# A change to a kernel

A Trainium2 kernel in raw Bass. Each change is traced through the code before it is run; then its result is given, and at the end why.

## The inputs

From the reference program:

~~~python
kernel_name = 'mk_conv_seq_d1_conv_nchw512_dae8b6'
_drawn_inputs = setup_inputs
def setup_inputs(seed: int = 0):
    np.random.seed(seed)
    _w = jnp.asarray
    def _rec_inputs():
        import jax
        import jax.numpy as jnp
        _gk = jax.random.key(seed)
        x = 7.22e-05 + 1 * jax.random.normal(jax.random.fold_in(_gk, 1), (16, 512, 32, 32), jnp.float32)
        return x
    x = _rec_inputs()
    def _L0_conv_setup():
        import jax, jax.numpy as jnp
        import numpy as np
        N_HEADS = 8
        key = jax.random.key(seed)
        k1, k2, k3 = jax.random.split(key, 3)
        B, C, H, W = (16, 512, 32, 32)
        x = jax.random.normal(k1, (B, C, H, W), dtype=jnp.float32)
        w_qkv = jax.random.normal(k2, (C, 3 * C), dtype=jnp.float32) * C ** (-0.5)
        b_qkv = jnp.zeros((3 * C,), dtype=jnp.float32)
        w_proj = jax.random.normal(k3, (C, C), dtype=jnp.float32) * C ** (-0.5)
        b_proj = jnp.zeros((C,), dtype=jnp.float32)
        return {'x': x, 'w_qkv': w_qkv, 'b_qkv': b_qkv, 'w_proj': w_proj, 'b_proj': b_proj}
    _L0_conv_all = _L0_conv_setup()
    _L0_conv_in = {k: v for k, v in _L0_conv_all.items() if k in ('w_qkv', 'b_qkv', 'w_proj', 'b_proj', )}
    del _L0_conv_all
    return {
        "x": x,
        "L0_conv_w_qkv": _L0_conv_in["w_qkv"],
        "L0_conv_b_qkv": _L0_conv_in["b_qkv"],
        "L0_conv_w_proj": _L0_conv_in["w_proj"],
        "L0_conv_b_proj": _L0_conv_in["b_proj"],
    }
def setup_inputs(seed=0):
    import zlib
    import numpy as np
    out = dict(_drawn_inputs(seed))
    spreads = {'L0_conv_b_qkv': (0.0, 0.1), 'L0_conv_b_proj': (0.0, 0.1)}
    factors = {}
    for name, (base, spread) in spreads.items():
        noise = np.random.default_rng([zlib.crc32(name.encode()), seed]).standard_normal(out[name].shape)
        drawn = base * np.exp(spread * noise) if base else spread * noise
        out[name] = jnp.asarray(drawn.astype(out[name].dtype))
    for name, factor in factors.items():
        out[name] = (out[name] * factor).astype(out[name].dtype)
    return out
~~~

## The kernel

This version passes the check below.

~~~python
import concourse.bass as bass
from concourse import mybir
from contextlib import ExitStack
def attention_kernel(nc, x, w_qkv, b_qkv, w_proj, b_proj, ident, out):
    f32, f32r = mybir.dt.float32, mybir.dt.float32r
    ACT = mybir.ActivationFunctionType
    ALU = mybir.AluOpType
    AXX = mybir.AxisListType.X
    P = 128
    BATCH, C, S = x.shape
    HEADS = 8
    D = C // HEADS
    SCALE = float(D) ** -0.5
    KT = C // P
    NH = 2
    HALF = S // NH
    PAIRS = HEADS // 2
    IT = S // P
    UNITS = HEADS * IT
    QT = IT // NH
    QUARTER = 2 * P
    PVS = UNITS // 2
    TERMS = [(k, i, j) for k in range(KT) for i, j in ((0, 0), (0, 1), (1, 0))]
    KT_TERMS = len(TERMS) // KT
    PROJECT = {}
    def place(start, shares, *group):
        assert sum(shares) == len(TERMS)
        each = 2 if group[0] == "v" else 1
        for e, share in enumerate(shares):
            u = start[0] * IT + start[1] + e
            if share:
                PROJECT[u // IT, u % IT] = (*group, each * sum(shares[:e]), each * sum(shares[:e + 1]),
                                            e == len(shares) - 1)
    place((0, 0), [3, 2, 1, 1, 2, 2, 1], "qk", 2, 0, False)
    place((0, 7), [2, 3, 3, 2, 2], "qk", 2, 1, False)
    place((1, 4), [4, 4, 4], "qk", 3, 0, False)
    place((1, 7), [4, 4, 4], "qk", 3, 1, False)
    place((2, 2), [6, 6], "v", 1, 0, False)
    place((2, 4), [6, 6], "v", 1, 1, False)
    place((2, 6), [6, 6], "qk", 4, 0, False)
    place((3, 0), [6, 6], "qk", 4, 1, False)
    place((3, 2), [6, 6], "v", 1, 2, False)
    place((3, 4), [6, 6], "v", 1, 3, False)
    place((3, 6), [6, 6], "qk", 5, 0, False)
    place((4, 0), [4, 4, 4], "qk", 5, 1, False)
    place((4, 3), [3, 3, 3, 3], "qk", 6, 0, False)
    place((4, 7), [3, 3, 3, 3], "qk", 6, 1, False)
    place((5, 3), [3, 3, 3, 3], "qk", 7, 0, False)
    place((5, 7), [3, 3, 3, 3], "qk", 7, 1, False)
    place((6, 3), [4, 4, 4], "qk", 0, 0, True)
    place((6, 6), [6, 6], "v", 0, 0, True)
    place((7, 0), [6, 6], "v", 0, 1, True)
    place((7, 2), [6, 6], "qk", 0, 1, True)
    place((7, 4), [6, 6], "v", 0, 2, True)
    place((7, 6), [6, 6], "v", 0, 3, True)
    X_CHUNKS = KT * NH
    RING = 3
    X_SPLIT = {divmod(5 * IT + 7 + c, IT): (c,) for c in range(X_CHUNKS)}
    X_LOAD = {slot: (cs[0] + RING,) for slot, cs in X_SPLIT.items() if cs[0] + RING < X_CHUNKS}
    X_LOAD[1, 3] = range(RING)
    V_PLACE = (1, 2, 1, 0)
    V_HEADS = [0, 1, 2, 3, 6, 7, 4, 5]
    NOTHING = ("", 0, 0, False, 0, 0, False)
    GROUPS0, GROUPS = 8, 32
    QK0, QKS = 4, 2 * HEADS
    V0, VS = 4, 2 * PAIRS
    FILLS = 2 * UNITS
    OUTS = KT * NH
    W_PARTS = 5
    COPIED = 2 * 16
    SLOT_OF = [i % RING for i in range(X_CHUNKS + OUTS)]
    LOADS0 = [2, 2, 1]
    LOADS = [SLOT_OF.count(i) for i in range(RING)]
    def x_chunk(b, c):
        k, n = c % KT, c // KT
        return x[b, k * P:(k + 1) * P, n * HALF:(n + 1) * HALF]
    def tile_of(t, b, g):
        n, m = g // KT, g % KT
        return t[b, m * P:(m + 1) * P, n * HALF:(n + 1) * HALF]
    ctx = ExitStack()
    with ctx:
        def sb(name, shape, dt=f32):
            return ctx.enter_context(nc.sbuf_tensor(name, shape, dt))
        def sem(name):
            return ctx.enter_context(nc.semaphore(name))
        wqk = [sb(f"wqk_{s}", [P, KT, HEADS, P], f32r) for s in "hl"]
        wv = [sb(f"wv_{s}", [P, KT, HEADS, D], f32r) for s in "hl"]
        wp = [sb(f"wp_{s}", [P, KT, C], f32r) for s in "hl"]
        xs = [sb(f"x_{s}", [P, KT, S], f32r) for s in "hl"]
        q_hl = [sb(f"q_hl{i}", [P, S], f32r) for i in range(2)]
        k_hh = [sb(f"k_hh{i}", [P, S], f32r) for i in range(2)]
        k_ll = [sb(f"k_ll{i}", [P, S], f32r) for i in range(2)]
        v_hl = sb("v_hl", [P, IT, 6, P], f32r)
        pt = [sb(f"pt_{s}", [P, 2, IT, QUARTER], f32r) for s in "hl"]
        os_ = [t[:].rearrange("p i a b -> p (i a b)").rearrange("p (k s) -> p k s", k=KT) for t in pt]
        probs_both = sb("probs", [P, 2, S])
        probs = [probs_both[:, i, :] for i in range(2)]
        o = sb("o", [P, PAIRS, S])
        ring = [sb(f"ring{i}", [P, HALF]) for i in range(RING)]
        idm = sb("idm", [P, P])
        bqk = sb("bqk", [P, HEADS])
        bv = sb("bv", [P, PAIRS])
        bp = sb("bp", [P, KT])
        negmax = sb("negmax", [P, 2])
        sums = sb("sums", [P, 2])
        rinv = sb("rinv", [P, 2])
        W = 3 * C
        o_flat = o[:].rearrange("p a b -> p (a b)")
        probs_flat = probs_both[:].rearrange("p i s -> p (i s)")
        w_stage = [m[:, at:at + W].rearrange("p (h c) -> p h c", h=HEADS)
                   for m, at in ((o_flat, 0), (o_flat, W), (probs_flat, 0), (o_flat, 0))]
        wp_stage = o_flat[:, W:W + KT * C].rearrange("p (k n) -> p k n", k=KT)
        x_stage = [(ring[c][:], 1) for c in range(RING)] + [(ring[0][:], 2)] + [
            (m[:, at:at + HALF], 1) for m, at in ((o_flat, 2 * W), (o_flat, 2 * W + HALF), (probs_flat, W))
        ] + [(ring[1][:], 2)]
        X_FIRST = [k + n * KT for k in range(KT) for n in range(NH)]
        scores = [ctx.enter_context(nc.psum_tensor(f"scores{i}", [P, S], f32)) for i in range(2)]
        turned = [ctx.enter_context(nc.psum_tensor(f"turned{i}", [P, 4, P], f32)) for i in range(2)]
        turned_flat = [t[:].rearrange("p j c -> p (j c)") for t in turned]
        ps_o = ctx.enter_context(nc.psum_tensor("ps_o", [P, HALF], f32))
        ps_g = ctx.enter_context(nc.psum_tensor("ps_g", [P, HALF], f32))
        halves = [scores[i][:, n * HALF:(n + 1) * HALF] for i in range(2) for n in range(NH)]
        const_loaded = sem("const_loaded")
        w_loaded = [sem(f"w_loaded{i}") for i in range(KT)]
        wp_loaded = sem("wp_loaded")
        w_high = sem("w_high")
        w_low = sem("w_low")
        b_scaled = sem("b_scaled")
        ring_loaded = [sem(f"ring_loaded{i}") for i in range(RING)]
        x_loaded = [ring_loaded[0], ring_loaded[1], ring_loaded[2], ring_loaded[0]] + [
            sem(f"x_staged{i}") for i in range(3)] + [ring_loaded[1]]
        x_high = sem("x_high")
        x_low = sem("x_low")
        group_done = sem("group_done")
        qk_high = sem("qk_high")
        qk_low = sem("qk_low")
        qk_copied = sem("qk_copied")
        v_high = sem("v_high")
        v_low = sem("v_low")
        scores_done = sem("scores_done")
        max_done = sem("max_done")
        exp_done = sem("exp_done")
        recip_done = sem("recip_done")
        norm_done = sem("norm_done")
        fill_done = sem("fill_done")
        fill_high = sem("fill_high")
        fill_low = sem("fill_low")
        pv_done = sem("pv_done")
        olow_done = sem("olow_done")
        o_done = sem("o_done")
        os_high = sem("os_high")
        os_low = sem("os_low")
        os_low_pool = sem("os_low_pool")
        out_done = sem("out_done")
        stored = sem("stored")
        v_banks = [ps_g[:], ps_o[:]] + turned_flat
        def w_parts(k):
            q = ([t[:, k, :, 0:D] for t in wqk], w_stage[k][:, :, 0:D], SCALE)
            key = ([t[:, k, :, D:P] for t in wqk], w_stage[k][:, :, D:P], 1.0)
            v = [([t[:, k, to:to + count, :] for t in wv],
                  w_stage[k][:, V_HEADS[to]:V_HEADS[to] + count, P:P + D], 1.0)
                 for to, count in ((0, 4), (4, 2), (6, 2))]
            return [q, key] + v
        def v_place(half, pair):
            at = 2 * min(V_PLACE[2 * half:2 * half + 2])
            return v_hl[:, 2 * pair:2 * pair + 2, at:at + 4, :]
        def o_rows(half_index):
            head, n = half_index // 2, half_index % 2
            at = head % 2 * D
            return o[at:at + D, head // 2, n * HALF:(n + 1) * HALF], slice(D - at, P - at)
        block = ctx.enter_context(nc.Block())
        @block.sync
        def _(sp):
            def copy_k(head, n, nqk):
                cols = slice(n * HALF, (n + 1) * HALF)
                sp.wait_ge(qk_low, nqk + 1)
                for kk in (k_hh[head % 2], k_ll[head % 2]):
                    kk = kk[:, cols].bitcast(f32)
                    sp.dma_start(kk[0:D], kk[D:P]).then_inc(qk_copied, 16)
            sp.sem_inc(stored, 16)
            for k in range(KT):
                for c in (k, k + KT):
                    dst, loads = x_stage[c]
                    if loads == 2:
                        sp.wait_ge(x_low, X_FIRST.index(0 if c == RING else 1) + 1)
                    sp.dma_start(dst, x_chunk(0, c)).then_inc(x_loaded[c], 16)
                if k == KT - 1:
                    sp.wait_ge(w_low, W_PARTS)
                sp.dma_start(w_stage[k], w_qkv[k * P:(k + 1) * P, :].rearrange("p (h c) -> p h c", h=HEADS)
                             ).then_inc(w_loaded[k], 16)
            bq = b_qkv.rearrange("(h c) -> c h", c=3 * D)
            sp.dma_start(bqk[:], bq[0:P, :], allow_slow_non_contiguous=True).then_inc(const_loaded, 16)
            bvv = b_qkv.rearrange("(k a c) -> a c k", a=2, c=3 * D)
            for a in range(2):
                sp.dma_start(bv[a * D:(a + 1) * D, :], bvv[a, 2 * D:3 * D, :],
                             allow_slow_non_contiguous=True).then_inc(const_loaded, 16)
            sp.dma_start(bp[:], b_proj.rearrange("(m c) -> c m", c=P),
                         allow_slow_non_contiguous=True).then_inc(const_loaded, 16)
            sp.dma_start(idm[:], ident).then_inc(const_loaded, 16)
            sp.wait_ge(w_low, 2 * W_PARTS)
            sp.wait_ge(x_low, X_FIRST.index(KT) + 1)
            sp.dma_start(wp_stage, w_proj.rearrange("(k p) n -> p k n", p=P)).then_inc(wp_loaded, 16)
            for head in range(2):
                for n in range(NH):
                    copy_k(head, n, 2 * head + n)
            def body(b, more):
                nqk = QKS * b + QK0
                step = 0
                loads = list(LOADS0)
                for h in range(HEADS):
                    for t in range(IT):
                        kind, head, n, ahead, first, to, done = PROJECT.get((h, t), NOTHING)
                        if kind == "qk" and done and (more or not ahead):
                            copy_k(head, n, nqk + step)
                            step += 1
                        if more and (h, t) in X_LOAD:
                            if (h, t) == (1, 3):
                                sp.wait_ge(stored, 16 * OUTS * b + 16)
                            for c in X_LOAD[h, t]:
                                if c >= RING:
                                    sp.wait_ge(x_low, X_CHUNKS * b + (X_CHUNKS + c - RING + 1))
                                sp.dma_start(ring[c % RING][:], x_chunk(b + 1, c)
                                             ).then_inc(ring_loaded[c % RING], 16)
                if more:
                    sp.wait_ge(x_low, X_CHUNKS * b + 2 * X_CHUNKS)
                else:
                    sp.wait_ge(stored, 16 * OUTS * b + 16)
                for g in range(RING):
                    i = (X_CHUNKS + g) % RING
                    sp.dma_start(ring[i][:], tile_of(x, b, g)).then_inc(ring_loaded[i], 16)
                if more:
                    for n in range(NH):
                        copy_k(1, n, nqk + step)
                        step += 1
                for g in range(OUTS):
                    i = (X_CHUNKS + g) % RING
                    sp.wait_ge(out_done, OUTS * b + (g + 2))
                    sp.dma_start(tile_of(out, b, g), ring[i][:]).then_inc(stored, 16)
                    if g + RING < OUTS:
                        sp.wait_ge(stored, 16 * OUTS * b + 16 * (g + 2))
                        sp.dma_start(ring[i][:], tile_of(x, b, g + RING)).then_inc(ring_loaded[i], 16)
            with sp.Fori(0, BATCH - 1) as b:
                body(b, True)
            body(BATCH - 1, False)
            sp.wait_ge(stored, 16 * OUTS * BATCH + 16)
        @block.tensor
        def _(pe):
            def product(bank, w, w_col, r, r_col, first, to):
                for e in range(first, to):
                    k, i, j = TERMS[e]
                    last = nc.tensor.matmul(bank, w_col(w[i], k), r_col(r[j], k),
                                            start=e == 0, stop=e == len(TERMS) - 1)
                return last
            def project_qk(bank, head, n, first=0, to=len(TERMS)):
                return product(bank, wqk, lambda w, k: w[:, k, head, :],
                               xs, lambda a, k: a[:, k, n * HALF:(n + 1) * HALF], first, to)
            def project_v(bank, half, pair, first, to):
                for e in range(first, to):
                    tile, term = divmod(e, len(TERMS))
                    k, i, j = TERMS[term]
                    at = (2 * pair + tile) * P
                    last = nc.tensor.matmul(bank[:, tile * 4 * D:(tile + 1) * 4 * D], xs[j][:, k, at:at + P],
                                            wv[i][:, k, 4 * half:4 * half + 4, :],
                                            start=term == 0, stop=term == len(TERMS) - 1)
                return last
            def project_out(bank, g, terms):
                n, m = g // KT, g % KT
                return product(bank, wp, lambda w, k: w[:, k, m * P:(m + 1) * P],
                               os_, lambda a, k: a[:, k, n * HALF:(n + 1) * HALF], *terms)
            def score(u):
                head, it = u // IT, u % IT
                i = head % 2
                for n in range(NH):
                    for e, kk in enumerate((k_hh, k_ll)):
                        last = nc.tensor.matmul(scores[u % 2][:, n * HALF:(n + 1) * HALF],
                                                q_hl[i][:, it * P:(it + 1) * P],
                                                kk[i][:, n * HALF:(n + 1) * HALF],
                                                start=e == 0, stop=e == 1)
                return last
            def turn(bank, blocks):
                for j, blk in enumerate(blocks):
                    last = nc.tensor.transpose(turned[bank][:, j, :], blk, idm[:])
                return last
            for k in range(KT):
                pe.wait_ge(x_low, NH * (k + 1))
                pe.wait_ge(w_low, W_PARTS * (k + 1))
                for i in range(QK0):
                    last = project_qk(halves[i], i // 2, i % 2, k * KT_TERMS, (k + 1) * KT_TERMS)
                    if k == KT - 1:
                        last.then_inc(group_done, 1)
            for i in range(V0):
                if i == 2:
                    pe.wait_ge(qk_copied, COPIED * QK0)
                    for u in range(2):
                        score(u).then_inc(scores_done, 1)
                project_v(v_banks[i], 0, i, 0, 2 * len(TERMS)).then_inc(group_done, 1)
            pe.wait_ge(const_loaded, 16 * 5)
            def body(b, more):
                fill, nqk, nv = 0, QK0, V0
                last_g = "out"
                def g_free():
                    if last_g == "qk":
                        pe.wait_ge(qk_low, QKS * b + nqk)
                    elif last_g == "v":
                        pe.wait_ge(v_low, VS * b + nv)
                    else:
                        pe.wait_ge(out_done, OUTS * b + 1)
                        pe.wait_ge(qk_low, QKS * b + nqk)
                        pe.wait_ge(v_low, VS * b + nv)
                def attend(q, part, fills):
                    head, quarter = q // (IT // 2), q % (IT // 2)
                    cols = slice((quarter % 2) * QUARTER, (quarter % 2 + 1) * QUARTER)
                    if part == 0:
                        pe.wait_ge(fill_low, FILLS * b + fills)
                        if q == 0:
                            pe.wait_ge(out_done, OUTS * b + 1)
                        elif q % 2 == 0:
                            pe.wait_ge(o_done, 2 * HEADS * b + q // 2)
                        if q == PVS // 2:
                            pe.wait_ge(v_low, VS * b + (V0 + VS // 2))
                    for jt in range(QT * part, QT * (part + 1)):
                        for e in range(2):
                            last = nc.tensor.matmul(ps_o[:, cols], v_hl[:, jt, 2 * V_PLACE[head // 2] + head % 2, :],
                                                    pt[e][:, q % 2, jt, :],
                                                    start=jt == 0 and e == 0, stop=jt == IT - 1 and e == 1)
                    if part:
                        last.then_inc(pv_done, 1)
                for h in range(HEADS):
                    for t in range(IT):
                        u = h * IT + t
                        before = fill
                        if more or u + 2 < UNITS:
                            nxt = (u + 2) % UNITS
                            pe.wait_ge(exp_done, UNITS * b + (u + 1))
                            if nxt % IT == 0:
                                pe.wait_ge(qk_copied, COPIED * QKS * b + COPIED * nqk)
                            score(nxt).then_inc(scores_done, 1)
                        pe.wait_ge(norm_done, UNITS * b + (u + 1))
                        for f in range(2):
                            if u == 0:
                                pe.wait_ge(qk_low, QKS * b + QK0)
                                pe.wait_ge(v_low, VS * b + V0)
                            else:
                                pe.wait_ge(fill_low, FILLS * b + (fill - 1))
                            turn(fill % 2, [probs[u % 2][:, j * P:(j + 1) * P]
                                            for j in range(QT * f, QT * (f + 1))]).then_inc(fill_done, 1)
                            fill += 1
                        if u >= 2:
                            attend(u // 2 - 1, u % 2, before)
                        kind, which, part, ahead, first, to, done = PROJECT.get((h, t), NOTHING)
                        if kind and (more or not ahead):
                            if first == 0:
                                g_free()
                            if kind == "qk" and ahead:
                                for k in sorted({TERMS[e][0] for e in range(first, to) if e % KT_TERMS == 0}):
                                    pe.wait_ge(x_low, X_CHUNKS * b + (X_CHUNKS + KT * part + k + 1))
                            last = (project_qk if kind == "qk" else project_v)(ps_g[:], which, part, first, to)
                            if done:
                                last.then_inc(group_done, 1)
                                nqk += kind == "qk"
                                nv += kind == "v"
                                last_g = kind
                for part in range(2):
                    attend(PVS - 1, part, fill)
                if more:
                    g_free()
                    project_qk(ps_g[:], 1, 0).then_inc(group_done, 1)
                    project_qk(turned_flat[0], 1, 1).then_inc(group_done, 1)
                    nqk += NH
                    last_g = "qk"
                if not more:
                    pe.wait_ge(w_low, W_PARTS * KT + 2)
                for g in range(OUTS):
                    n = g // KT
                    if g == 0:
                        pe.wait_ge(o_done, 2 * HEADS * b + 2 * HEADS)
                        pe.wait_ge(w_low, W_PARTS * KT + 2)
                    elif g == 1:
                        if more:
                            pe.wait_ge(qk_low, QKS * b + (nqk - 1))
                        else:
                            g_free()
                    else:
                        pe.wait_ge(out_done, OUTS * b + g)
                    bank = ps_o if g % 2 == 0 else ps_g
                    if g % KT == 0:
                        each = len(TERMS) // KT
                        for k in range(KT):
                            pe.wait_ge((os_low, os_low_pool)[n], KT * b + (k + 1))
                            last = project_out(bank[:], g, (k * each, (k + 1) * each))
                    else:
                        last = project_out(bank[:], g, (0, len(TERMS)))
                    last.then_inc(group_done, 1)
            with pe.Fori(0, BATCH - 1) as b:
                body(b, True)
            body(BATCH - 1, False)
        @block.scalar
        def _(act):
            def exponentials(u, unit):
                act.wait_ge(max_done, unit + 1)
                nc.scalar.activation(probs[u % 2][:], scores[u % 2][:], ACT.Exp, bias=negmax[:, u % 2:u % 2 + 1],
                                     scale=1.0, accum_out=sums[:, u % 2:u % 2 + 1]).then_inc(exp_done, 1)
            def qk_high_part(head, n, bank):
                cols = slice(n * HALF, (n + 1) * HALF)
                for dst, rows in ((q_hl, slice(0, D)), (k_hh, slice(D, P))):
                    nc.scalar.activation(dst[head % 2][rows, cols], bank[rows, :], ACT.Identity,
                                         bias=bqk[rows, head:head + 1], scale=1.0).then_inc(qk_high, 1)
            def split_x(c, src):
                k, n = c % KT, c // KT
                nc.scalar.activation(xs[0][:, k, n * HALF:(n + 1) * HALF], src,
                                     ACT.Copy).then_inc(x_high, 1)
            def v_high_part(half, pair, bank):
                nc.scalar.activation(v_place(half, pair)[:, :, :, 0:D],
                                     bank.rearrange("p (j a d) -> p j a d", j=2, a=4),
                                     ACT.Copy).then_inc(v_high, 1)
            for k in range(KT):
                for c in (k, k + KT):
                    src, loads = x_stage[c]
                    act.wait_ge(x_loaded[c], 16 * loads)
                    split_x(c, src)
                act.wait_ge(w_loaded[k], 16)
                for dst, src, scale in w_parts(k):
                    nc.scalar.activation(dst[0], src, ACT.Copy, scale=scale).then_inc(w_high, 1)
            act.wait_ge(wp_loaded, 16)
            for i in range(2):
                nc.scalar.activation(wp[0][:, 2 * i:2 * i + 2, :], wp_stage[:, 2 * i:2 * i + 2, :],
                                     ACT.Copy).then_inc(w_high, 1)
            act.wait_ge(b_scaled, 1)
            for i in range(QK0):
                act.wait_ge(group_done, i + 1)
                qk_high_part(i // 2, i % 2, halves[i])
            for i in range(V0):
                if i == 2:
                    for u in range(2):
                        exponentials(u, u)
                act.wait_ge(group_done, QK0 + i + 1)
                v_high_part(0, i, v_banks[i])
            def body(b, more):
                fill, group = 0, GROUPS0
                loads = list(LOADS0)
                def lower_half_out(half_index):
                    act.wait_ge(pv_done, PVS * b + 2 * (half_index + 1))
                    out, other = o_rows(half_index)
                    nc.scalar.copy(out, ps_o[other, :]).then_inc(olow_done, 1)
                for h in range(HEADS):
                    for t in range(IT):
                        u = h * IT + t
                        for f in range(2):
                            act.wait_ge(fill_done, FILLS * b + (fill + 1))
                            if u == 0 and f == 0:
                                act.wait_ge(group_done, GROUPS * b + GROUPS0)
                            elif u % 2 == 0 and u >= 4 and f == 0:
                                act.wait_ge(pv_done, PVS * b + (u // 2 - 1))
                            col = (u % 2) * P
                            nc.scalar.activation(pt[0][:, u // 2 % 2, QT * f:QT * (f + 1), col:col + P],
                                                 turned[fill % 2][:],
                                                 ACT.Copy).then_inc(fill_high, 1)
                            fill += 1
                        if more or u + 2 < UNITS:
                            exponentials(u, UNITS * b + (u + 2))
                        kind, head, n, ahead, first, to, done = PROJECT.get((h, t), NOTHING)
                        if u % 4 == 1 and u >= 5:
                            lower_half_out((u - 5) // 4)
                        if done and (more or not ahead):
                            group += 1
                            act.wait_ge(group_done, GROUPS * b + group)
                            if kind == "qk":
                                qk_high_part(head, n, ps_g)
                            else:
                                v_high_part(head, n, ps_g[:])
                        for c in X_SPLIT.get((h, t), ()) if more else ():
                            slot = c % RING
                            loads[slot] += 1
                            act.wait_ge(ring_loaded[slot], 16 * LOADS[slot] * b + 16 * loads[slot])
                            split_x(c, ring[slot][:])
                lower_half_out(2 * HEADS - 1)
                for n in range(NH):
                    for k in range(KT):
                        if k == 2 and more:
                            group += 1
                            act.wait_ge(group_done, GROUPS * b + group)
                            qk_high_part(1, n, ps_g if n == 0 else turned_flat[0])
                        if k == KT - 1 and n == 0:
                            act.wait_ge(o_done, 2 * HEADS * b + 2 * HEADS)
                        nc.scalar.activation(os_[0][:, k, n * HALF:(n + 1) * HALF], o[:, k, n * HALF:(n + 1) * HALF],
                                             ACT.Copy).then_inc(os_high, 1)
            with act.Fori(0, BATCH - 1) as b:
                body(b, True)
            body(BATCH - 1, False)
        @block.vector
        def _(dve):
            def maximum(u, unit):
                dve.wait_ge(scores_done, unit + 1)
                nc.vector.tensor_reduce(negmax[:, u % 2:u % 2 + 1], scores[u % 2][:], AXX, ALU.max,
                                        negate=True).then_inc(max_done, 1)
            def reciprocal(u, unit):
                dve.wait_ge(exp_done, unit + 1)
                nc.vector.reciprocal(rinv[:, u % 2:u % 2 + 1], sums[:, u % 2:u % 2 + 1]).then_inc(recip_done, 1)
            def qk_low_part(head, n, bank, high_parts):
                i, cols = head % 2, slice(n * HALF, (n + 1) * HALF)
                for e, (dst, to, high, rows) in enumerate(((q_hl[i], slice(D, P), q_hl[i], slice(0, D)),
                                                           (k_ll[i], slice(D, P), k_hh[i], slice(D, P)))):
                    dve.wait_ge(qk_high, high_parts + (e + 1))
                    last = nc.vector.scalar_tensor_tensor(out=dst[to, cols], in0=bank[rows, :],
                                                          scalar=bqk[rows, head:head + 1],
                                                          in1=high[rows, cols].bitcast(f32),
                                                          op0=ALU.add, op1=ALU.subtract)
                last.then_inc(qk_low, 1)
            def v_low_part(half, pair, bank, high_parts):
                v = v_place(half, pair)
                dve.wait_ge(v_high, high_parts + 1)
                nc.vector.tensor_tensor(v[:, :, :, D:P], bank.rearrange("p (j a d) -> p j a d", j=2, a=4),
                                        v[:, :, :, 0:D].bitcast(f32), ALU.subtract).then_inc(v_low, 1)
            nc.vector.memset(rinv[:], 0.0).then_inc(out_done, 1)
            for k in range(KT):
                for part, (dst, src, scale) in enumerate(w_parts(k)):
                    dve.wait_ge(w_high, W_PARTS * k + part + 1)
                    nc.vector.scalar_tensor_tensor(out=dst[1], in0=src, scalar=scale, in1=dst[0].bitcast(f32),
                                                   op0=ALU.mult, op1=ALU.subtract).then_inc(w_low, 1)
            dve.wait_ge(const_loaded, 16 * 5)
            nc.vector.tensor_scalar(bqk[0:D, :], bqk[0:D, :], SCALE, None, ALU.mult).then_inc(b_scaled, 1)
            for i in range(2):
                dve.wait_ge(w_high, W_PARTS * KT + i + 1)
                nc.vector.tensor_tensor(wp[1][:, 2 * i:2 * i + 2, :], wp_stage[:, 2 * i:2 * i + 2, :],
                                        wp[0][:, 2 * i:2 * i + 2, :].bitcast(f32),
                                        ALU.subtract).then_inc(w_low, 1)
            dve.wait_ge(b_scaled, 1)
            for i in range(QK0):
                qk_low_part(i // 2, i % 2, halves[i], 2 * i)
            for i in range(V0):
                if i == 2:
                    for u in range(2):
                        maximum(u, u)
                    for u in range(2):
                        reciprocal(u, u)
                v_low_part(0, i, v_banks[i], i)
            def body(b, more):
                fill, nqk, nv = 0, QK0, V0
                loads = list(LOADS0)
                def whole_out(half_index):
                    out, other = o_rows(half_index)
                    rows = slice(D - other.start, P - other.start)
                    bias = bv[rows, half_index // 4:half_index // 4 + 1]
                    dve.wait_ge(olow_done, 2 * HEADS * b + (half_index + 1))
                    nc.vector.scalar_tensor_tensor(out=out, in0=ps_o[rows, :], scalar=bias, in1=out,
                                                   op0=ALU.add, op1=ALU.add).then_inc(o_done, 1)
                for h in range(HEADS):
                    for t in range(IT):
                        u = h * IT + t
                        ahead_unit = more or u + 2 < UNITS
                        if ahead_unit:
                            maximum(u, UNITS * b + (u + 2))
                        for f in range(2):
                            dve.wait_ge(fill_high, FILLS * b + (fill + 1))
                            part = (slice(None), u // 2 % 2, slice(QT * f, QT * (f + 1)),
                                    slice((u % 2) * P, (u % 2 + 1) * P))
                            nc.vector.tensor_tensor(pt[1][part], turned[fill % 2][:], pt[0][part].bitcast(f32),
                                                    ALU.subtract).then_inc(fill_low, 1)
                            fill += 1
                        if ahead_unit:
                            reciprocal(u, UNITS * b + (u + 2))
                        kind, head, n, ahead, first, to, done = PROJECT.get((h, t), NOTHING)
                        if u % 4 == 1 and u >= 5:
                            whole_out((u - 5) // 4)
                        if done and (more or not ahead):
                            if kind == "qk":
                                qk_low_part(head, n, ps_g, 2 * QKS * b + 2 * nqk)
                                nqk += 1
                            else:
                                v_low_part(head, n, ps_g[:], VS * b + nv)
                                nv += 1
                        for c in X_SPLIT.get((h, t), ()) if more else ():
                            loads[c % RING] += 1
                whole_out(2 * HEADS - 1)
                for n in range(NH):
                    for k in range(KT):
                        if k == 2 and more:
                            qk_low_part(1, n, ps_g if n == 0 else turned_flat[0], 2 * QKS * b + 2 * nqk)
                            nqk += 1
                        if n:
                            continue
                        dve.wait_ge(os_high, 2 * KT * b + (k + 1))
                        src = o[:, k, n * HALF:(n + 1) * HALF]
                        if k == KT - 1:
                            dve.wait_ge(o_done, 2 * HEADS * b + 2 * HEADS)
                        nc.vector.tensor_tensor(os_[1][:, k, n * HALF:(n + 1) * HALF], src,
                                                os_[0][:, k, n * HALF:(n + 1) * HALF].bitcast(f32),
                                                ALU.subtract).then_inc(os_low, 1)
                for g in range(OUTS):
                    slot = (X_CHUNKS + g) % RING
                    loads[slot] += 1
                    group = GROUPS0 + (GROUPS - OUTS) - (0 if more else 8) + g + 1
                    dve.wait_ge(group_done, GROUPS * b + group)
                    dve.wait_ge(ring_loaded[slot], 16 * LOADS[slot] * b + 16 * loads[slot])
                    nc.vector.scalar_tensor_tensor(out=ring[slot][:], in0=(ps_o if g % 2 == 0 else ps_g)[:],
                                                   scalar=bp[:, g % KT:g % KT + 1], in1=ring[slot][:],
                                                   op0=ALU.add, op1=ALU.add).then_inc(out_done, 1)
            with dve.Fori(0, BATCH - 1) as b:
                body(b, True)
            body(BATCH - 1, False)
        @block.gpsimd
        def _(pool):
            def split_x(c, src):
                k, n = c % KT, c // KT
                cols = slice(n * HALF, (n + 1) * HALF)
                nc.gpsimd.tensor_tensor(xs[1][:, k, cols], src, xs[0][:, k, cols].bitcast(f32),
                                        ALU.subtract).then_inc(x_low, 1)
            def normalise(u, unit):
                pool.wait_ge(recip_done, unit + 1)
                nc.gpsimd.tensor_tensor(probs[u % 2][:], probs[u % 2][:],
                                        rinv[:, u % 2:u % 2 + 1].broadcast_to([P, S]),
                                        ALU.mult).then_inc(norm_done, 1)
            for i, c in enumerate(X_FIRST):
                pool.wait_ge(x_high, i + 1)
                split_x(c, x_stage[c][0])
            for u in range(2):
                normalise(u, u)
            def body(b, more):
                for h in range(HEADS):
                    for t in range(IT):
                        u = h * IT + t
                        if more or u + 2 < UNITS:
                            normalise(u, UNITS * b + (u + 2))
                        for c in X_SPLIT.get((h, t), ()) if more else ():
                            pool.wait_ge(x_high, X_CHUNKS * b + (X_CHUNKS + c + 1))
                            split_x(c, ring[c % RING][:])
                for k in range(KT):
                    pool.wait_ge(os_high, 2 * KT * b + (KT + k + 1))
                    nc.gpsimd.tensor_tensor(os_[1][:, k, HALF:S], o[:, k, HALF:S],
                                            os_[0][:, k, HALF:S].bitcast(f32),
                                            ALU.subtract).then_inc(os_low_pool, 1)
            with pool.Fori(0, BATCH - 1) as b:
                body(b, True)
            body(BATCH - 1, False)
def kernel(x, L0_conv_w_qkv, L0_conv_b_qkv, L0_conv_w_proj, L0_conv_b_proj):
    import numpy as np
    import concourse.bacc as bacc
    from concourse.bass_utils import run_bass_kernel_spmd
    x = np.asarray(x)
    batch, channels, height, width = x.shape
    arrays = {
        "x_in": np.ascontiguousarray(x).reshape(batch, channels, height * width),
        "w_qkv_in": np.ascontiguousarray(L0_conv_w_qkv),
        "b_qkv_in": np.ascontiguousarray(L0_conv_b_qkv),
        "w_proj_in": np.ascontiguousarray(L0_conv_w_proj),
        "b_proj_in": np.ascontiguousarray(L0_conv_b_proj),
        "ident_in": np.eye(128, dtype=np.float32),
    }
    nc = bacc.Bacc("TRN2", target_bir_lowering=False, num_devices=1)
    ins = [nc.dram_tensor(n, a.shape, mybir.dt.from_np(a.dtype), kind="ExternalInput").ap()
           for n, a in arrays.items()]
    out = nc.dram_tensor("out", arrays["x_in"].shape, mybir.dt.float32, kind="ExternalOutput").ap()
    attention_kernel(nc, *ins, out)
    result = run_bass_kernel_spmd(nc, [arrays], core_ids=[0])
    return result.results[0]["out"].reshape(x.shape)
~~~

## The check

Each version is built for the chip and then run in the instruction-level simulator with its race detector on. The run must end, and the outputs must be finite and agree with the reference within bounds. A version can fail by a data race, a semaphore race, a deadlock, NaN or inf, wrong values, a read of memory that it has not written, or a refusal by the build. The simulator fills memory that was never written with NaN and refuses most reads of bytes that still belong to an earlier tile.

## Change 1, to the kernel above

~~~diff
--- before.py
+++ after.py
@@ -67,8 +67,8 @@
     FILLS = 2 * UNITS
     OUTS = KT * NH
     W_PARTS = 5
-    COPIED = 2 * 16
-    SLOT_OF = [i % RING for i in range(X_CHUNKS + OUTS)]
+    COPIED = NH * 2 * 16
+    SLOT_OF = [c % RING for c in range(X_CHUNKS)]
     LOADS0 = [2, 2, 1]
     LOADS = [SLOT_OF.count(i) for i in range(RING)]
     def x_chunk(b, c):
@@ -134,7 +134,7 @@
         group_done = sem("group_done")
         qk_high = sem("qk_high")
         qk_low = sem("qk_low")
-        qk_copied = sem("qk_copied")
+        k_copied = [sem(f"k_copied{i}") for i in range(2)]
         v_high = sem("v_high")
         v_low = sem("v_low")
         scores_done = sem("scores_done")
@@ -148,6 +148,7 @@
         pv_done = sem("pv_done")
         olow_done = sem("olow_done")
         o_done = sem("o_done")
+        residual_loaded = [sem(f"residual_loaded{g}") for g in range(OUTS)]
         os_high = sem("os_high")
         os_low = sem("os_low")
         os_low_pool = sem("os_low_pool")
@@ -164,6 +165,8 @@
         def v_place(half, pair):
             at = 2 * min(V_PLACE[2 * half:2 * half + 2])
             return v_hl[:, 2 * pair:2 * pair + 2, at:at + 4, :]
+        def o_chunk(g):
+            return o[:, g % KT, g // KT * HALF:(g // KT + 1) * HALF]
         def o_rows(half_index):
             head, n = half_index // 2, half_index % 2
             at = head % 2 * D
@@ -176,7 +179,7 @@
                 sp.wait_ge(qk_low, nqk + 1)
                 for kk in (k_hh[head % 2], k_ll[head % 2]):
                     kk = kk[:, cols].bitcast(f32)
-                    sp.dma_start(kk[0:D], kk[D:P]).then_inc(qk_copied, 16)
+                    sp.dma_start(kk[0:D], kk[D:P]).then_inc(k_copied[head % 2], 16)
             sp.sem_inc(stored, 16)
             for k in range(KT):
                 for c in (k, k + KT):
@@ -206,7 +209,6 @@
             def body(b, more):
                 nqk = QKS * b + QK0
                 step = 0
-                loads = list(LOADS0)
                 for h in range(HEADS):
                     for t in range(IT):
                         kind, head, n, ahead, first, to, done = PROJECT.get((h, t), NOTHING)
@@ -215,30 +217,23 @@
                             step += 1
                         if more and (h, t) in X_LOAD:
                             if (h, t) == (1, 3):
-                                sp.wait_ge(stored, 16 * OUTS * b + 16)
+                                sp.wait_ge(x_low, X_CHUNKS * b + X_CHUNKS)
                             for c in X_LOAD[h, t]:
                                 if c >= RING:
                                     sp.wait_ge(x_low, X_CHUNKS * b + (X_CHUNKS + c - RING + 1))
                                 sp.dma_start(ring[c % RING][:], x_chunk(b + 1, c)
                                              ).then_inc(ring_loaded[c % RING], 16)
-                if more:
-                    sp.wait_ge(x_low, X_CHUNKS * b + 2 * X_CHUNKS)
-                else:
-                    sp.wait_ge(stored, 16 * OUTS * b + 16)
-                for g in range(RING):
-                    i = (X_CHUNKS + g) % RING
-                    sp.dma_start(ring[i][:], tile_of(x, b, g)).then_inc(ring_loaded[i], 16)
-                if more:
-                    for n in range(NH):
-                        copy_k(1, n, nqk + step)
-                        step += 1
                 for g in range(OUTS):
-                    i = (X_CHUNKS + g) % RING
+                    n, k = divmod(g, KT)
+                    if g == KT and more:
+                        for half in range(NH):
+                            copy_k(1, half, nqk + step)
+                            step += 1
+                    sp.wait_ge((os_low, os_low_pool)[n], KT * b + (k + 1))
+                    sp.dma_start(o_chunk(g), tile_of(x, b, g)).then_inc(residual_loaded[g], 16)
+                for g in range(OUTS):
                     sp.wait_ge(out_done, OUTS * b + (g + 2))
-                    sp.dma_start(tile_of(out, b, g), ring[i][:]).then_inc(stored, 16)
-                    if g + RING < OUTS:
-                        sp.wait_ge(stored, 16 * OUTS * b + 16 * (g + 2))
-                        sp.dma_start(ring[i][:], tile_of(x, b, g + RING)).then_inc(ring_loaded[i], 16)
+                    sp.dma_start(tile_of(out, b, g), o_chunk(g)).then_inc(stored, 16)
             with sp.Fori(0, BATCH - 1) as b:
                 body(b, True)
             body(BATCH - 1, False)
@@ -290,7 +285,7 @@
                         last.then_inc(group_done, 1)
             for i in range(V0):
                 if i == 2:
-                    pe.wait_ge(qk_copied, COPIED * QK0)
+                    pe.wait_ge(k_copied[0], COPIED)
                     for u in range(2):
                         score(u).then_inc(scores_done, 1)
                 project_v(v_banks[i], 0, i, 0, 2 * len(TERMS)).then_inc(group_done, 1)
@@ -333,7 +328,8 @@
                             nxt = (u + 2) % UNITS
                             pe.wait_ge(exp_done, UNITS * b + (u + 1))
                             if nxt % IT == 0:
-                                pe.wait_ge(qk_copied, COPIED * QKS * b + COPIED * nqk)
+                                pe.wait_ge(k_copied[(h + 1) % 2],
+                                           COPIED * (HEADS // 2) * b + COPIED * (1 + (h + 1) // 2))
                             score(nxt).then_inc(scores_done, 1)
                         pe.wait_ge(norm_done, UNITS * b + (u + 1))
                         for f in range(2):
@@ -440,6 +436,8 @@
                 loads = list(LOADS0)
                 def lower_half_out(half_index):
                     act.wait_ge(pv_done, PVS * b + 2 * (half_index + 1))
+                    if half_index == 0:
+                        act.wait_ge(stored, 16 * OUTS * b + 16)
                     out, other = o_rows(half_index)
                     nc.scalar.copy(out, ps_o[other, :]).then_inc(olow_done, 1)
                 for h in range(HEADS):
@@ -536,7 +534,6 @@
                 v_low_part(0, i, v_banks[i], i)
             def body(b, more):
                 fill, nqk, nv = 0, QK0, V0
-                loads = list(LOADS0)
                 def whole_out(half_index):
                     out, other = o_rows(half_index)
                     rows = slice(D - other.start, P - other.start)
@@ -569,8 +566,6 @@
                             else:
                                 v_low_part(head, n, ps_g[:], VS * b + nv)
                                 nv += 1
-                        for c in X_SPLIT.get((h, t), ()) if more else ():
-                            loads[c % RING] += 1
                 whole_out(2 * HEADS - 1)
                 for n in range(NH):
                     for k in range(KT):
@@ -587,13 +582,11 @@
                                                 os_[0][:, k, n * HALF:(n + 1) * HALF].bitcast(f32),
                                                 ALU.subtract).then_inc(os_low, 1)
                 for g in range(OUTS):
-                    slot = (X_CHUNKS + g) % RING
-                    loads[slot] += 1
                     group = GROUPS0 + (GROUPS - OUTS) - (0 if more else 8) + g + 1
                     dve.wait_ge(group_done, GROUPS * b + group)
-                    dve.wait_ge(ring_loaded[slot], 16 * LOADS[slot] * b + 16 * loads[slot])
-                    nc.vector.scalar_tensor_tensor(out=ring[slot][:], in0=(ps_o if g % 2 == 0 else ps_g)[:],
-                                                   scalar=bp[:, g % KT:g % KT + 1], in1=ring[slot][:],
+                    dve.wait_ge(residual_loaded[g], 16 * b + 16)
+                    nc.vector.scalar_tensor_tensor(out=o_chunk(g), in0=(ps_o if g % 2 == 0 else ps_g)[:],
+                                                   scalar=bp[:, g % KT:g % KT + 1], in1=o_chunk(g),
                                                    op0=ALU.add, op1=ALU.add).then_inc(out_done, 1)
             with dve.Fori(0, BATCH - 1) as b:
                 body(b, True)
~~~

### Trace

1. The hunks in order.
- Constants: `COPIED` goes from 32 to `NH * 2 * 16` = 64. `SLOT_OF` covers only the 8 x chunks, so `LOADS` changes.
- Semaphores: `qk_copied` becomes `k_copied[0]` and `k_copied[1]`.
- Eight `residual_loaded` semaphores are added.
- `o_chunk(g)` is a half-row piece of `o`, [128, 512] fp32.
- `copy_k` increments `k_copied[head % 2]`.
- SP body: the unused `loads` goes. At (1, 3) the wait is on `x_low` instead of `stored`. The tail loads residuals into `o` and stores from `o`; the ring is no longer used there.
- PE prologue: the wait before the first two scores is `k_copied[0] >= 64` instead of `qk_copied >= 128`.
- PE body: the head-switch wait goes by parity.
- ACT: `lower_half_out(0)` waits on `stored`.
- DVE: `loads` goes; the tail reads and writes `o_chunk(g)` after `residual_loaded[g]`.

2. Ring counts. `SLOT_OF` is 0,1,2,0,1,2,0,1, so `LOADS` = [3, 3, 2]. The prologue loads the ring twice, twice and once, which is `LOADS0` = [2, 2, 1]. One looping body issues c = 0, 3, 6 on slot 0, c = 1, 4, 7 on slot 1 and c = 2, 5 on slot 2. ACT's first wait for c = 0 at b = 0 is 16*3 on slot 0, the third load. At b = 1 it is 48 + 48 = 96, the sixth. The last loop trip, b = 14, waits for 48*14 + 48. All agree.

3. Ring reuse at (1, 3). Does `sp.wait_ge(x_low, X_CHUNKS * b + X_CHUNKS)` cover the old readers? Pool has made 8 increments in the prologue and 8 per earlier body, so the value is met only when every earlier split has finished. Each Pool split waited for the ACT split through `x_high`. DVE no longer touches the ring, so the lost `stored` wait has nothing left to protect there. Later loads, for example c = 3 at (5, 7), wait for `x_low` 8b + 9, the split of c = 0. That closes.

4. Counts of `k_copied`. One `copy_k` adds 32, and one head has two of them, so 64 per head. After the prologue both semaphores end at 64. Per looping body, parity 0 gets heads 2, 4, 6 and the next batch's 0, and parity 1 gets 3, 5, 7 and the next 1: 256 each. The PE wait at h = 0 (head 1) is 256b + 64. At h = 1 (head 2) it is 256b + 128, at h = 2 (head 3) 256b + 128, and at h = 7 (next head 0) 256b + 320. Each is the exact total after that head's copies.

5. Can a later head's copies fill a count? Head 4 shares parity with head 2. Its first group finishes at (2, 7), while PE waited for head 2 at (1, 6). Head 3's first group finishes at (1, 6), after PE waited for head 1 at (0, 6). Head 0 ahead finishes its first half at (6, 5), after the head 6 wait at (5, 6). Head 1 ahead is projected after the body's loop, beyond the head 7 wait at (6, 6). The increments of the next head of one parity therefore always follow the wait. The same order protects the source rows `kk[D:P]` from ACT's next write, so that is closed too.

6. The PE prologue wait. What else did the old wait order? It asked for 128 = all four `copy_k` calls, and each of those begins with `sp.wait_ge(qk_low, nqk + 1)`. The last needs `qk_low >= 4`, so DVE had finished all of `halves[0]` to `halves[3]`.

The new wait, `pe.wait_ge(k_copied[0], COPIED)`, needs only `copy_k(0, 0)` and `copy_k(0, 1)`, which are issued after `qk_low` 1 and 2. It implies that DVE has finished `halves[0]` and `halves[1]`, and ACT with them.

The banks: `halves = [scores[i][:, n * HALF:(n + 1) * HALF] for i in range(2) for n in range(NH)]`. `halves[2]` and `halves[3]` are the two banks of `scores[1]`, and they hold head 1's projections.

7. What does PE write next? `for u in range(2): score(u)` writes `scores[u % 2]`. `score(0)` fills `scores[0]`, whose readers are covered. `score(1)` fills `scores[1]`, both banks, with `start=e == 0` overwriting.

Who still reads there? ACT, in `qk_high_part(1, 0, halves[2])` and `qk_high_part(1, 1, halves[3])`, after `group_done` 3 and 4. DVE, in `qk_low_part(1, n, halves[2 + n], ...)`, after `qk_high` 5 to 8.

8. Could something else order them? PE's instructions before `score(1)` are `project_v` for i = 0 and 1, with no wait, and the `k_copied[0]` wait. Between `score(0)` and `score(1)` there is no wait. The earlier `x_low` and `w_low` waits concern operands before the projections. The only other link would be DVE or ACT through the head 0 copies, but SP issues those after `qk_low` reaches 1 and 2, and DVE's third and fourth parts come after that point. SP's queue does not help either: head 1's copies come later on it, and PE waits only for head 0's. PE at `score(1)` and DVE or ACT at `halves[2]` and `halves[3]` are thus unordered. The Trainium skill page on PSUM says that two engines on one bank and quadrant at once collide and that such accesses must be guarded by bank. Program order alone gives PE no knowledge of DVE.

The DMA's roughly 2 µs might let DVE finish first in time, but that is timing and not an order. This is a write against a read of the same PSUM bytes.

9. The tail. SP waits `os_low` 4b + k + 1 for g = 0 to 3 and `os_low_pool` for g = 4 to 7. Each increment follows the read of that same chunk of `o` by DVE or Pool, and both waited for `os_high`, so ACT's read is done as well. `os_` lives in `pt`, not `o`. DVE then waits `residual_loaded[g]` 16b + 16, one DMA per trip, and SP stores after `out_done` 8b + g + 2, counting the memset's one. That is ordered.

10. Reuse of `o` in the next batch. `lower_half_out(0)` waits `stored` 128b + 16: the initial 16 plus all 8b stores in full. DVE's `whole_out` follows via `olow_done`, and later halves follow in ACT order. There is no cycle: the stores of batch b need `out_done` only, and the `copy_k` calls at g = 4 need `qk_low`, which DVE gives without waiting for SP's residuals. In the last body the copies are skipped and `stored` ends at 2064.

11. Weighing. Ring counts, parity counts, residual loads and stores all hold. The fault is in the prologue: narrowing the wait to head 0 frees `score(1)` to overwrite `scores[1]` before head 1's projections are known to be read. It is met before any body runs, and nothing orders the pair. Stale or wrong values would be only its consequence; the forecast is a data race on PSUM.

Verdict before the run: it fails with a data race (chance of passing: 5 in 100).

### Result

The version failed with a data race.

~~~text
PsumBankConflict: PSUM bank conflict (core 0): PE WRITE(scores1) and the earlier Activation READ(scores1) both use PSUM bank 2, partitions 0-31, and nothing orders them: the earlier instruction is Activation instruction #35 and engine PE is only synchronized with Activation instructions through #34.
Prior Instruction I-5181 : ACT Activation wait:S[group_done]>=3 out=[dt.float32r@q_hl1_set:[[1024, 64], [1, 512]]] in=[dt.float32@scores1_set:[[1024, 64], [1, 512]], dt.float32@bqk_set+1:[[8, 64], [1, 1]], 1, 0] func=ActivationFunctionType.Identity  update:S[qk_high]++1
Current Instruction I-505 :  PE Matmult out=[dt.float32@scores1_set:[[1024, 128], [1, 512]]] in=[dt.float32r@k_hh0_set:[[1024, 128], [1, 512]], dt.float32r@q_hl0_set+128:[[1024, 128], [1, 128]]] start_tensor_calc=True stop_tensor_calc=False tile_size=(128, 128) tile_position=(0, 0) 
~~~

## Trying a fix

Steps 6 to 8 found this fault. In the message, the current PE write to `scores1` is I-505, from `score(1)`; the earlier ACT read is I-5181, waiting `group_done` 3, from `qk_high_part(1, 0, halves[2])`. `pe.wait_ge(k_copied[0], COPIED)` covers neither it nor `halves[3]`. PE needs `qk_low` at `QK0`.

~~~diff
--- before.py
+++ after.py
@@ -287,4 +287,5 @@
                 if i == 2:
                     pe.wait_ge(k_copied[0], COPIED)
+                    pe.wait_ge(qk_low, QK0)
                     for u in range(2):
                         score(u).then_inc(scores_done, 1)
~~~

`qk_low` reaches 4 only after DVE's read of `halves[3]`, and that part waited for `qk_high` 8, so all reads by ACT and DVE of both score tensors precede `score(1)`. The wait adds no cycle: its producers need only `group_done` 4, already issued, and the bias scaling. Later increments need later PE projections. The parity counts and the reuse of `o` recount correctly; a second fault in the tail, hidden until now, is the remaining risk. Chance of passing: 90 in 100.

The patched version passed the check.

The run confirms that the added wait cures the fault; the patched version was not run on a chip. `score(0)`, which writes only `scores[0]`, now also waits for head 1's parts, so that overlap is given up; a wait between the two scores would also serve. The forecast's "need only `group_done` 4, already issued, and the bias scaling" is false: ACT and DVE first split `wp`, after `wp_loaded`, which the head 0 copies already required.

## Why change 1 failed

The deciding rule, from the Trainium skill's PSUM page, is that accesses of two engines to one bank and quadrant must be ordered. Before the change, the wait for all four `copy_k` calls supplied that order, besides making the k operands ready. By that page, an overlap on a chip raises an error and corrupts reads. The copies' DMA latency may hide it, but does not order it (not run).

The trace in hindsight. Steps 6 to 8 decided it. The DVE reads of the same banks, which step 7 lists, are unordered by the same lines, though the message names only the ACT read.

The patched version keeps the rest of change 1 and passes, which agrees with the closed doubts of steps 2 to 5, 9 and 10.

To carry over. When a semaphore is split so that a consumer waits for fewer producers, list every buffer the old total released, PSUM banks about to be overwritten included, and not only the operands the consumer reads.
